# A change to a kernel

A Trainium2 kernel in raw Bass. Each change is traced through the code before it is run; then its result is given, and at the end why.

## The reference

~~~python
import numpy as np
import jax
import jax.numpy as jnp
def _softmax(x, axis=-1):
    return jax.nn.softmax(x, axis=axis)
def _gelu(x):
    return jax.nn.gelu(x, approximate=True)
def _silu(x):
    return jax.nn.silu(x)
def _sigmoid(x):
    return jax.nn.sigmoid(x)
def _layernorm(x, axis=-1, eps=1e-5):
    m = jnp.mean(x, axis=axis, keepdims=True)
    v = jnp.var(x, axis=axis, keepdims=True)
    return (x - m) / jnp.sqrt(v + eps)
def _scatter_add(tgt, idx, src, axis=0):
    return tgt.at[idx].add(src)
def _segment_sum(src, seg, n):
    return jax.ops.segment_sum(src, seg, n)
kernel_name = 'mk_adj_resnorm_d1_adj_256_fcae62'
def setup_inputs(seed: int = 0):
    np.random.seed(seed)
    _w = jnp.asarray
    def _rec_inputs():
        import jax
        import jax.numpy as jnp
        _gk = jax.random.key(seed)
        x = -0.0002928 + 1 * jax.random.normal(jax.random.fold_in(_gk, 1), (8, 2048, 256), jnp.float32)
        _a = jax.random.bernoulli(jax.random.fold_in(_gk, 2), 0.015625, (8, 2048, 2048))
        _a = jnp.logical_or(_a, jnp.swapaxes(_a, -1, -2))
        _a = jnp.logical_or(_a, jnp.eye(2048, dtype=bool))
        adj = _a.astype(jnp.int32)
        return x, adj
    x, adj = _rec_inputs()
    def _L0_gnn_setup():
        import jax, jax.numpy as jnp
        import numpy as np
        ALPHA = 0.2
        NEG_INF = -9000000000000000.0
        key = jax.random.key(seed)
        k1, k2, k3, k4 = jax.random.split(key, 4)
        B, N, D = (8, 2048, 256)
        h = jax.random.normal(k1, (B, N, D), dtype=jnp.float32)
        adj = jax.random.randint(k2, (B, N, N), 0, 2, dtype=jnp.int32)
        W = jax.random.normal(k3, (D, D), dtype=jnp.float32) * (1.0 / np.sqrt(D))
        a = jax.random.normal(k4, (2 * D, 1), dtype=jnp.float32) * 0.05
        return {'h': h, 'adj': adj, 'W': W, 'a': a}
    _L0_gnn_all = _L0_gnn_setup()
    _L0_gnn_in = {k: v for k, v in _L0_gnn_all.items() if k in ('W', 'a', )}
    del _L0_gnn_all
    return {
        "x": x,
        "adj": adj,
        "L0_gnn_W": _L0_gnn_in["W"],
        "L0_gnn_a": _L0_gnn_in["a"],
    }
def reference(x, adj, L0_gnn_W, L0_gnn_a):
    import jax
    import jax.numpy as jnp
    def _L0_gnn_ref(h, adj, W, a):
        import jax, jax.numpy as jnp
        import numpy as np
        ALPHA = 0.2
        NEG_INF = -9000000000000000.0
        Wh = jnp.einsum('bnd,od->bno', h, W)
        D = Wh.shape[-1]
        a1, a2 = (a[:D, 0], a[D:, 0])
        s1 = Wh @ a1
        s2 = Wh @ a2
        e = jax.nn.leaky_relu(s1[:, :, None] + s2[:, None, :], negative_slope=ALPHA)
        e = jnp.where(adj > 0, e, NEG_INF)
        attention = jax.nn.softmax(e, axis=-1)
        h_prime = jnp.einsum('bij,bjd->bid', attention, Wh)
        return h_prime
    x = _layernorm(x + _L0_gnn_ref(x, adj, L0_gnn_W, L0_gnn_a), axis=-1)
    return x
_drawn_inputs = setup_inputs
def setup_inputs(seed=0):
    import zlib
    import numpy as np
    out = dict(_drawn_inputs(seed))
    spreads = {}
    factors = {}
    for name, (base, spread) in spreads.items():
        noise = np.random.default_rng([zlib.crc32(name.encode()), seed]).standard_normal(out[name].shape)
        drawn = base * np.exp(spread * noise) if base else spread * noise
        out[name] = jnp.asarray(drawn.astype(out[name].dtype))
    for name, factor in factors.items():
        out[name] = (out[name] * factor).astype(out[name].dtype)
    return out
~~~

## The kernel

This version passes the check below. Parts that the changes do not touch are left out, as marked.

~~~python
import math
from contextlib import ExitStack
import concourse.bass as bass
from concourse import mybir
P = 128
ALPHA = 0.2
NEG_INF = -9.0e15
LN_EPS = 1e-5
SCORE_BOUND = 6.0
VAR_MIN, VAR_MAX = 1e-3, 256.0
XW_SCALE = 64.0
WH_SCALE = XW_SCALE * XW_SCALE
# ... lines 13 to 28 left out
QE, CE, DE = range(3)
NX = 3
# ... lines 31 to 39 left out
def gat_kernel(nc, x, adj, W, a, out):
    B, N, D = x.shape
    KB = D // P
    NT = N // P
    R = 4
    GR = R * P
    GN = N // GR
    TQ = 4
    QC = TQ * P
    DV = D + 1
    NM = NX + D
    NG = NM + 2
    STEPS = B * NT
    GROUPS = B * GN
# ... lines 54 to 57 left out
    s1_dram = nc.dram_tensor("s1_rows", [GROUPS, GR], F32, kind="Internal").ap()
    with ExitStack() as ctx:
        def sb(name, shape, dt=F32):
            return ctx.enter_context(nc.sbuf_tensor(name, shape, dt))
        def psum(name, shape, dt=F32):
            return ctx.enter_context(nc.psum_tensor(name, shape, dt))
        def sem(name):
            return ctx.enter_context(nc.semaphore(name))
        ident = sb("ident", [P, P])
# ... lines 67 to 70 left out
        adj_q = sb("adj_q", [P, TQ, R, QC], I32)
        mask = sb("mask", [P, N])
        w = sb("w", [P, 2, NT, GR])
        s1r = sb("s1r", [P, 2, GR])
        xg = sb("xg", [P, 2, R, D])
        xr = sb("xr", [P, 2, R, D])
        wt_hl = sb("wt_hl", [P, 2, KB, NM], F16)
        xT = sb("xT", [P, 2, 2, KB, P], F16)
        yb = sb("yb", [P, 2, R, D])
        dj = sb("dj", [P, 2])
        qc = sb("qc", [P, STEPS, 2])
        words = sb("words", [P, STEPS, 2])
        down = sb("down", [P, 4, 2])
# ... lines 84 to 91 left out
        code = sb("code", [P, 2, 2 * P], I32)
        bits = sb("bits", [P, 4], I32)
        consts = sb("consts", [P, 6])
        ok = sb("ok", [P, 2, R])
        all_ok = sb("all_ok", [P, 4])
        in_range = sb("in_range", [P, 2, STEPS, 2])
        verdict = sb("verdict", [P, 1], I32)
        ones = sb("ones", [P, P])
        g_st = sb("g_st", [P, 16])
        spare = sb("spare", [P, 4])
# ... lines 102 to 108 stand in the diff
        ident_ok = sem("ident_ok")
        wt_ps = sem("wt_ps")
        wt_ok = sem("wt_ok")
        consts_ok = sem("consts_ok")
        adj_in = [sem(f"adj_in{i}") for i in range(TQ)]
        x_in = [sem(f"x_in{i}") for i in range(2)]
        x_first = [sem(f"x_first{i}") for i in range(2)]
        xr_in = [sem(f"xr_in{i}") for i in range(2)]
        row_ps = sem("row_ps")
        s1_out = [sem(f"s1_out{i}") for i in range(2)]
        s1_in = [sem(f"s1_in{i}") for i in range(2)]
        stored = [sem(f"stored{i}") for i in range(2)]
        mask_ok = sem("mask_ok")
        folded = sem("folded")
        code_ok = sem("code_ok")
        codeT_ps = sem("codeT_ps")
        edges_ok = sem("edges_ok")
        w_ok = sem("w_ok")
        xT_ps = sem("xT_ps")
        xT_hi_ok = sem("xT_hi_ok")
        xT_ok = sem("xT_ok")
        wt_hi_ok = sem("wt_hi_ok")
        wt_lo_ok = sem("wt_lo_ok")
        wh_ps = sem("wh_ps")
        ext_ok = sem("ext_ok")
        dj_ok = sem("dj_ok")
        hi_ok = sem("hi_ok")
        lo_ok = sem("lo_ok")
        acc_ps = sem("acc_ps")
        words_ok = sem("words_ok")
        y_ok = sem("y_ok")
# ... lines 140 to 169 left out
        hi_chain = sem("hi_chain")
        U0, A0, B0 = 2, 1, 1
        g_x = xg[:, 0, 0]
        g_xT = s1r[:, 0, 0:KB * P].rearrange("p (k n) -> p k n", k=KB)
        g_wh = v[:].rearrange("p b t k d -> p (b t k d)").bitcast(F32)[:, 0:NT * NG].rearrange("p (t d) -> p t d", t=NT)
        g_adj = adj_q[:, 0].rearrange("p r j -> p (r j)")
        g_s2, g_m, g_e = [adj_q[:, i].rearrange("p r j -> p (r j)").bitcast(F32) for i in (1, 2, 3)]
        g_pT = w[:, 0].rearrange("p t q -> p (t q)")[:, 0:N].rearrange("p (t q) -> p t q", t=NT)
        g_xr, g_y, g_sq, g_out = xr[:, 0, 0], yb[:, 0, 0], yb[:, 0, 1], yb[:, 1, 0]
        g_ps_t = acc + [ps_c, ps_e]
        g_s2_dram = s1_dram.rearrange("(b g) c -> b (g c)", b=B)
        word_half = words[:].bitcast(F16).rearrange("p s (k h) -> p s k h", h=2)
        w_half = w[:].bitcast(F16).rearrange("p g t (i h) -> p g t h i", h=2)
        LOW, HIGH = 0, 1
        bytes_of = mask[:].bitcast(U8)
# ... lines 185 to 187 left out
        edge_bytes = ps_e[:].bitcast(U8)
        HI, LO = 0, 1
        block = ctx.enter_context(nc.Block())
        class At:
            def __init__(self, b, gp, gpar, c, par):
# ... lines 193 to 219 stand in the diff
            with nc.allow_non_contiguous_dma("512 words once"):
                sp.dma_start(a_sb[:], a.rearrange("(h c p) one -> p h (c one)", h=2, p=P)).then_inc(w_in, 16)
            def known(*values):
                for value in values:
                    if not isinstance(value, int):
                        sp.compute_val(value)
            def x_rows(X):
                return xf[bass.ds(X * GR, GR), :].rearrange("(c p) d -> p c d", p=P)
            def load_quad(X, c, masks):
                src = adjf[bass.ds(X * GR, GR), c * QC:(c + 1) * QC].rearrange("(p r) j -> p r j", r=R)
# ... lines 230 to 232 left out
            sp.dma_start(xg[:, 0], x_rows(0)).then_inc(x_in[0], 16)
            sp.dma_start(xg[:, 1], x_rows(1)).then_inc(x_in[1], 16)
            for i in range(2):
                sp.dma_start(xr[:, i], x_rows(2 + i)).then_inc(x_first[i], 16)
            for c in range(4):
                load_quad(0, c, 0)
            sp.wait_ge(xT_ps, 4)
            sp.dma_start(xg[:, 0], x_rows(4)).then_inc(x_in[0], 16)
            for c in range(3):
# ... lines 242 to 272 stand in the diff
                        k = b * NT + t
                        rows = xf[bass.ds(k * P, P), :]
                        known(k + 1, rows.offset * 4)
                        sp.wait_ge(g_xT_ps, k + 1)
                        sp.dma_start(g_x, rows).then_inc(g_x_in, 16)
                    row = g_s2_dram[bass.ds(b, 1), :]
                    known((b + 1) * NT + 1, row.offset * 4)
                    sp.wait_ge(g_wh_ok, (b + 1) * NT + 1)
# ... lines 281 to 285 left out
                    with sp.Fori(0, NT) as t:
                        k = b * NT + t
                        rows, arows, orows = xf[bass.ds(k * P, P), :], adjf[bass.ds(k * P, P), :], outf[bass.ds(k * P, P), :]
# ... lines 289 to 295 left out
                sp.wait_ge(g_stored, B * NT * 16 + 16)
            sp.wait_ge(verdict_ok, 1)
# ... lines 298 to 300 left out
        def _(pool):
            nc.gpsimd.memset(ident[:], 0.0).then_inc(ident_zero, 1)
            pool.wait_ge(ident_zero, 1)
            nc.gpsimd.affine_select(out=ident[:], in_=ident[:], compare_op=ALU.not_equal, fill=1.0, base=0,
# ... lines 305 to 324 stand in the diff
                    wait(pool, o_ok, s - 1)
                    wait(pool, pool_chain, s * K + 1)
                    nc.gpsimd.tensor_tensor(rs[:, i:i + 1], ve[:, i:i + 1], consts[:, 1:2], ALU.pow).then_inc(pool_chain, 1)
                    wait(pool, pool_chain, s * K + 2)
# ... lines 329 to 335 stand in the diff
            pe.wait_ge(w_in, 32)
            for kb in range(KB):
                for ob in range(KB):
                    mm = pe.transpose(acc[0][:, kb * D + ob * P:kb * D + (ob + 1) * P],
                                      w_sb[:, ob, kb * P:(kb + 1) * P], ident[:])
            mm.then_inc(acc_ps, A0)
            for kb in range(KB):
                for ob in range(KB):
                    mm = pe.matmul(acc[1][:, 2 * kb:2 * kb + 2], w_sb[:, ob, kb * P:(kb + 1) * P],
# ... lines 345 to 354 stand in the diff
                for i in range(2):
# ... lines 356 to 408 stand in the diff
                with pe.Fori(0, B) as b:
                    with pe.Fori(0, NT) as t:
# ... lines 411 to 417 stand in the diff
                        for kb in range(KB):
                            mm = pe.matmul(ps_w[0][:, 0:NG], g_xT[:, kb, :], wt[:, kb, :],
                                           start=(kb == 0), stop=(kb == KB - 1))
                        mm.then_inc(g_wh_ps, 1)
                    with pe.Fori(0, NT) as t:
                        k = b * NT + t
                        pe.wait_ge(g_p_ok, k + 1)
                        for j in range(NT):
                            mm = pe.transpose(g_ps_t[j // TQ][:, j % TQ * P:(j % TQ + 1) * P],
                                              g_e[:, j * P:(j + 1) * P], ident[:])
                        mm.then_inc(g_pT_ps, 1)
# ... lines 429 to 435 stand in the diff
            with pe.If(pe.value_load(verdict[0:1, 0:1], min_val=0, max_val=1) != 0):
                general()
        @block.scalar
        def _(act):
            act.wait_ge(consts_ok, 13)
            nc.scalar.activation(spare[:, 0:1], consts[:, 0:1], ACT.Exp)
            act.wait_ge(wt_ps, 1)
            nc.scalar.activation(wt[:, :, NX:NM], acc[0][:, 0:KB * D].rearrange("p (k o) -> p k o", k=KB), ACT.Copy)
            sc12 = acc[1][:, 0:2 * KB].rearrange("p (k o) -> p k o", k=KB)
# ... lines 445 to 456 stand in the diff
                group = at.G if last >= 0 else at.G - 1
                k = at.s - back + 1
                wait(act, rs_ok, k)
                nc.scalar.activation(yb[:, slot, c], yb[:, slot, c], ACT.Identity,
                                     bias=nb[:, c % 2:c % 2 + 1], scale=rs[:, c % 2:c % 2 + 1]).then_inc(o_ok, 1)
                if c == 3:
# ... lines 463 to 510 stand in the diff
            def general():
                with act.Fori(0, B * NT) as k:
                    act.wait_ge(g_e_ok, k + 1)
                    nc.scalar.activation(g_e, g_e, ACT.Exp, bias=g_st[:, 1:2],
                                         accum_out=g_st[:, 2:3]).then_inc(g_p_ok, 1)
                    act.wait_ge(g_var_ok, k + 1)
                    nc.scalar.activation(g_st[:, 12:13], g_st[:, 11:12], ACT.Sqrt).then_inc(g_std_ok, 1)
# ... lines 518 to 521 left out
        def _(dve):
# ... lines 523 to 526 left out
            nc.vector.memset(consts[:, 4:5], LOG_Q).then_inc(consts_ok, 1)
            nc.vector.memset(down[:], ROUND_DOWN).then_inc(consts_ok, 1)
            nc.vector.memset(consts[:, 5:6], -0.5).then_inc(consts_ok, 1)
            nc.vector.memset(bits[:, 0:1].bitcast(U8), 1).then_inc(consts_ok, 1)
            for k in range(1, 4):
                nc.vector.memset(bits[:, k:k + 1], k).then_inc(consts_ok, 1)
            for i in range(2):
                nc.vector.memset(ps_w[i][:, NM:NM + 1], WH_SCALE).then_inc(consts_ok, 1)
            nc.vector.memset(ok[:], 1.0).then_inc(stored[0], 16)
# ... lines 536 to 560 stand in the diff
                    i = self.i
                    wait(dve, acc_ps, self.k + A0)
                    self.rd = link(nc.vector.reciprocal(rd[:, i:i + 1], acc[i][:, D:DV]))
                def residual(self):
                    i, at = self.i, self.at
                    if self.c == 0:
                        wait(dve, xr_in[self.slot], 32 * at.b + 16 * at.gp + 16)
                        wait(dve, stored[self.slot], 32 * at.b + 16 * at.gp + 16)
# ... lines 569 to 588 left out
            def first_mask(slot):
                dve.wait_ge(adj_in[slot], 16)
                nc.vector.tensor_scalar(
                    bytes_of[:, slot * QC * R:(slot + 1) * QC * R].rearrange("p (j r) -> p r j", r=R),
                    adj_q[:, slot], 0, 1.0, ALU.is_gt, ALU.mult).then_inc(mask_ok, 1)
            def fold(pair, half):
                wait(dve, mask_ok, pair * 2 + 2)
                nc.vector.scalar_tensor_tensor(out=quarters[:, half, 0::2], in0=quarters[:, half, 1::2],
                                               scalar=bits[:, 1:2], in1=quarters[:, half, 0::2],
                                               op0=ALU.logical_shift_left, op1=ALU.bitwise_or).then_inc(folded, 1)
            def pack(pair, half):
                wait(dve, folded, pair + 1)
                wait(dve, codeT_ps, pair - 1)
                nc.vector.scalar_tensor_tensor(out=code[:, half], in0=quarters[:, half, 2],
                                               scalar=bits[:, 2:3], in1=quarters[:, half, 0],
                                               op0=ALU.logical_shift_left, op1=ALU.bitwise_or).then_inc(code_ok, 1)
            def unpack(c, pair, m):
                wait(dve, codeT_ps, pair + 1)
                wait(dve, w_ok, m)
                for i in range(2):
                    k = c % 2 * 2 + i
                    if k == 0:
                        last = nc.vector.tensor_scalar(edge_words[:, i], codeT[:, c // 2], bits[:, 0:1], None,
                                                       ALU.bitwise_and)
                    else:
                        last = nc.vector.tensor_scalar(edge_words[:, i], codeT[:, c // 2], bits[:, k:k + 1], bits[:, 0:1],
                                                       ALU.logical_shift_right, ALU.bitwise_and)
                last.then_inc(edges_ok, 1)
            def neighbours(c, first):
                wait(dve, words_ok, first + c + 1)
                return link(nc.vector.tensor_scalar(cq[:, c % 2], words[:, bass.ds((first + c) * TQ, TQ), 1],
                                                    1.0, None, ALU.mult))
            def weights(c, m, slot, quad):
                wait(dve, edges_ok, m + 1)
                wait(dve, dve_chain, quad)
                for j in range(TQ):
                    last = nc.vector.scalar_tensor_tensor(out=w[:, slot, c * TQ + j], in0=s1r[:, slot],
                                                          scalar=cq[:, c % 2, j:j + 1],
# ... lines 627 to 655 stand in the diff
                        rows.variance()
# ... lines 657 to 679 stand in the diff
            rows.moments()
            rows.variance()
            rows.check()
            flat = [in_range[:, i].rearrange("p s c -> p (s c)") for i in range(2)]
            nc.vector.memset(ones[:], 1.0).then_inc(ok_all_chain, 1)
            nc.vector.tensor_scalar(in_range[:, 0], qc[:], Q_MAX, None, ALU.is_lt).then_inc(ok_all_chain, 1)
            dve.wait_ge(ok_all_chain, 2)
            nc.vector.scalar_tensor_tensor(out=in_range[:, 1], in0=qc[:], scalar=Q_MIN, in1=in_range[:, 0],
                                           op0=ALU.is_gt, op1=ALU.mult).then_inc(ok_all_chain, 1)
# ... lines 689 to 695 left out
            nc.vector.tensor_scalar(verdict[:], ps_w[0][:, 0:1], P - 0.5, None, ALU.is_lt).then_inc(verdict_ok, 1)
            def general():
                CH = 11
                for i in range(2):
                    dve.wait_ge(stored[i], GROUPS // 2 * 16 + 16)
                for i, free in enumerate((g_xT_ps, g_wh_ok, g_mask_ok, g_res_ok)):
                    nc.vector.memset(g_st[:, i:i + 1], 0.0).then_inc(free, 1)
                nc.vector.memset(g_st[:, 4:5], 0.0).then_inc(g_stored, 16)
                with dve.Fori(0, B) as b:
# ... lines 705 to 711 stand in the diff
                          .then_inc(g_wh_ok, 1)
                    with dve.Fori(0, NT) as t:
                        k = b * NT + t
                        n = [0]
# ... lines 716 to 731 left out
                        nc.vector.tensor_scalar(g_st[:, 1:2], g_st[:, 0:1], -1.0, None, ALU.mult).then_inc(g_e_ok, 1)
                        dve.wait_ge(g_pT_ps, k + 1)
                        for j in range(NT // TQ):
                            cp = nc.vector.tensor_copy(g_pT[:, j * TQ:(j + 1) * TQ].rearrange("p t q -> p (t q)"),
                                                       g_ps_t[j][:])
                        cp.then_inc(g_pT_ok, 1)
                        dve.wait_ge(g_p_ok, k + 1)
# ... lines 739 to 745 stand in the diff
                        link(nc.vector.tensor_scalar(g_st[:, 10:11], g_st[:, 4:5], 1.0 / D, None, ALU.mult))
                        link(nc.vector.tensor_scalar(g_y, g_y, g_st[:, 10:11], None, ALU.subtract))
                        link(nc.vector.scalar_tensor_tensor(out=g_sq, in0=g_y, scalar=1.0 / D, in1=g_y,
                                                            op0=ALU.mult, op1=ALU.mult, accum_out=g_st[:, 5:6]))
                        nc.vector.tensor_scalar(g_st[:, 11:12], g_st[:, 5:6], LN_EPS, None, ALU.add).then_inc(g_var_ok, 1)
# ... lines 751 to 753 left out
                        nc.vector.tensor_scalar(g_out, g_y, g_st[:, 13:14], None, ALU.mult).then_inc(g_y_ok, 1)
# ... lines 755 to 774 left out
~~~

## The check

Each version is built for the chip and then run in the instruction-level simulator with its race detector on. The run must end, and the outputs must be finite and agree with the reference within bounds. A version can fail by a data race, a semaphore race, a deadlock, NaN or inf, wrong values, a read of memory that it has not written, or a refusal by the build. The simulator fills memory that was never written with NaN and refuses most reads of bytes that still belong to an earlier tile. The race detector takes semaphore waits and drains, with what follows from them, as order. Queue order serves between TensorE's matmuls and transposes, except in the row-tile case below; on another engine it does not order a compute instruction's write after an earlier compute instruction's read, whatever the distance. It also counts as data races, when nothing orders them, two engines on one PSUM bank and 32-partition quadrant, reads included; two matmuls from different row tiles of one tiling mode into one bank and quadrant; and two Pool instructions in which different Q7 cores both read or both write the same 16 partitions, the cores being counted from each operand's start partition. A wait on an engine's compute instruction covers its earlier compute instructions. Most reads of SBUF or PSUM bytes last written under another tensor's name are refused, padding included.

## Change 1, to the kernel above

~~~diff
--- before.py
+++ after.py
@@ -102,7 +102,7 @@
         ps_c = psum("ps_c", [P, 512])
         ps_e = psum("ps_e", [P, 512])
         acc = [psum(f"acc{i}", [P, 512]) for i in range(2)]
-        ps_x = psum("ps_x", [P, 512])
+        ps_x = [psum(f"ps_x{i}", [P, 512]) for i in range(2)]
         ps_w = [psum(f"ps_w{i}", [P, 512]) for i in range(2)]
         w_in = sem("w_in")
         ident_zero = sem("ident_zero")
@@ -193,27 +193,19 @@
                 self.b, self.gp, self.gpar, self.c, self.par = b, gp, gpar, c, par
                 self.G = b * GN + gp * 2 + gpar
                 self.s = self.G * 4 + c
-                last = isinstance(b, int) and isinstance(gp, int)
-                G = self.G if last else 0
-                self.main = not (last and self.G < 0)
-                self.after_first = not last or self.s > 0
-                self.proj = not last or G + 4 < GROUPS
-                self.xpose = not last or self.s + 17 < STEPS
-                self.s1_out = not last or -3 <= G < GROUPS - 3
-                self.split = not last or 0 <= G < GROUPS - 1
-                self.row = last and self.s == -11
-                self.first_masks = {-12: 1, -11: 2, -7: 3, -4: 4}.get(self.s) if last else None
-                self.first_fold = {-10: 0, -4: 1}.get(self.s) if last else None
-                self.first_pair = {-9: 0, -3: 1}.get(self.s) if last else None
-                self.first_quad = {-9: 0, -6: 1, -3: 2, -1: 3}.get(self.s) if last else None
-                self.fold = c % 2 == 1 and (not last or TQ <= self.s + 5 < STEPS)
-                self.mask = not last or TQ <= self.s + 7 < STEPS
+                self.after_first = self.s > 0
+                self.proj = self.G + 4 < GROUPS
+                self.xpose = self.s + 17 < STEPS
+                self.s1_out = self.G < GROUPS - 3
+                self.split = self.G < GROUPS - 1
+                self.fold = c % 2 == 1 and self.s + 5 < STEPS
+                self.mask = self.s + 7 < STEPS
         def wait(eng, s, value):
             if not isinstance(value, int) or value > 0:
                 eng.wait_ge(s, value)
-        def run(eng, group):
-            for g in range((B + 1) * GN):
-                group(g // GN - 1, g % GN // 2, g % 2, (g // GN + 1) % 2)
+        def run(group):
+            for g in range(GROUPS):
+                group(g // GN, g % GN // 2, g % 2, g // GN % 2)
         @block.sync
         def _(sp):
             sp.dma_start(w_sb[:], W.rearrange("(c p) k -> p c k", p=P)).then_inc(w_in, 16)
@@ -242,31 +234,25 @@
                 load_quad(1, c, c + 1)
             def group(b, gp, gpar, par):
                 G = b * GN + gp * 2 + gpar
-                static = isinstance(G, int)
-                if not static or -1 <= G < GROUPS - 2:
+                if -1 <= G < GROUPS - 2:
                     src = s1_dram[bass.ds(G + 2, 1), :].broadcast_to([P, GR])
-                    known(src.offset * 4, 32 * b + 16 * gp + 32, G * 4 + 4)
                     wait(sp, s1_out[gpar], 32 * b + 16 * gp + 32)
                     wait(sp, w_ok, G * 4 + 4)
                     sp.dma_start(s1r[:, gpar], src).then_inc(s1_in[gpar], 16)
-                if not static or 0 <= G <= GROUPS - 5:
-                    src = x_rows(min(G + 5, GROUPS - 1) if static else G + 5)
-                    known(G * 4 + 16, src.offset * 4)
+                if 0 <= G < GROUPS - 5:
                     wait(sp, xT_ps, G * 4 + 16)
-                    sp.dma_start(xg[:, (gpar + 1) % 2], src).then_inc(x_in[(gpar + 1) % 2], 16)
+                    sp.dma_start(xg[:, (gpar + 1) % 2], x_rows(G + 5)).then_inc(x_in[(gpar + 1) % 2], 16)
                 for c in range(4):
                     X, slot = (G + 2, 3) if c == 0 else (G + 3, c - 1)
-                    if not static or G >= -1 and X < GROUPS:
+                    if X < GROUPS:
                         load_quad(X, slot, G * 4 + c + 8)
-                    if c == 1 and (not static or -1 <= G < GROUPS - 1):
-                        src = x_rows(G + 1)
-                        known(src.offset * 4, G * 4 + B0)
+                    if c == 1 and G < GROUPS - 1:
                         wait(sp, bn_ok, G * 4 + B0)
-                        if static and G < 1:
+                        if G < 1:
                             sp.wait_ge(xT_ps, G * 4 + 16)
-                        sp.dma_start(xr[:, (gpar + 1) % 2], src).then_inc(xr_in[(gpar + 1) % 2], 16)
-            for g in range((B + 1) * GN):
-                group(g // GN - 1, g % GN // 2, g % 2, (g // GN + 1) % 2)
+                        sp.dma_start(xr[:, (gpar + 1) % 2], x_rows(G + 1)).then_inc(xr_in[(gpar + 1) % 2], 16)
+            group(-1, 1, 1, 1)
+            run(group)
             def general():
                 with sp.Fori(0, B) as b:
                     with sp.Fori(0, NT) as t:
@@ -305,20 +291,20 @@
                                     pattern=[[-1, P]], channel_multiplier=1).then_inc(ident_ok, 1)
             pool.wait_ge(consts_ok, 13)
             K = 3
+            def four_words(X):
+                wait(pool, ext_ok, X * 4 + 4)
+                four = qc[:, bass.ds(X * 4, 4), :]
+                nc.gpsimd.tensor_tensor(word_half[:, bass.ds(X * 4, 4), :, HIGH], four,
+                                        down[:], ALU.mult).then_inc(hi_chain, 1)
+                wait(pool, hi_chain, X + 1)
+                nc.gpsimd.tensor_tensor(word_half[:, bass.ds(X * 4, 4), :, LOW], four,
+                                        word_half[:, bass.ds(X * 4, 4), :, HIGH],
+                                        ALU.subtract).then_inc(words_ok, 1)
             def group(b, gp, gpar, par):
                 for c in range(4):
                     at = At(b, gp, gpar, c, par)
                     if c == 2 and at.proj:
-                        wait(pool, ext_ok, at.G * 4 + 20)
-                        four = qc[:, bass.ds(at.G * 4 + 16, 4), :]
-                        nc.gpsimd.tensor_tensor(word_half[:, bass.ds(at.G * 4 + 16, 4), :, HIGH], four,
-                                                down[:], ALU.mult).then_inc(hi_chain, 1)
-                        wait(pool, hi_chain, at.G + 5)
-                        nc.gpsimd.tensor_tensor(word_half[:, bass.ds(at.G * 4 + 16, 4), :, LOW], four,
-                                                word_half[:, bass.ds(at.G * 4 + 16, 4), :, HIGH],
-                                                ALU.subtract).then_inc(words_ok, 1)
-                    if not at.main:
-                        continue
+                        four_words(at.G + 4)
                     i, s = c % 2, at.s
                     wait(pool, bn_ok, s + 1 + B0)
                     nc.gpsimd.tensor_tensor(ve[:, i:i + 1], mv[:, gpar, c, 1:2], consts[:, 0:1], ALU.add).then_inc(pool_chain, 1)
@@ -329,7 +315,9 @@
                     nc.gpsimd.tensor_tensor(nm[:, i:i + 1], mv[:, gpar, c, 0:1], rs[:, i:i + 1], ALU.mult).then_inc(pool_chain, 1)
                     wait(pool, pool_chain, s * K + 3)
                     nc.gpsimd.tensor_tensor(nb[:, i:i + 1], consts[:, 2:3], nm[:, i:i + 1], ALU.subtract).then_inc(rs_ok, 1)
-            run(pool, group)
+            for X in range(GN):
+                four_words(X)
+            run(group)
         @block.tensor
         def _(pe):
             pe.wait_ge(ident_ok, 1)
@@ -345,10 +333,23 @@
                                    a_sb[:, :, ob], start=(ob == 0), stop=(ob == KB - 1))
             mm.then_inc(wt_ps, 1)
             PARTS = ((0, 0), (1, 0), (0, 1))
-            def x_tile(u, rows=xg):
+            def x_tile(n, u, rows):
                 for kb in range(KB):
-                    mm = pe.transpose(ps_x[:, kb * P:(kb + 1) * P], rows[:, u // 4, u % 4, kb * P:(kb + 1) * P], ident[:])
+                    mm = pe.transpose(ps_x[n % 2][:, kb * P:(kb + 1) * P], rows[:, u // 4, u % 4, kb * P:(kb + 1) * P], ident[:])
                 mm.then_inc(xT_ps, 1)
+            def project(i):
+                for kb in range(KB):
+                    for xp, wp in PARTS:
+                        mm = pe.matmul(ps_w[i][:, 0:NM], xT[:, i, xp, kb, :], wt_hl[:, wp, kb, :],
+                                       start=(kb == 0 and xp + wp == 0), stop=(kb == KB - 1 and wp == 1))
+                mm.then_inc(wh_ps, 1)
+            def aggregate(c, gpar, par, tiles):
+                for t in tiles:
+                    out, rows = acc[c % 2][:, 0:DV], slice(c * P, (c + 1) * P)
+                    pe.matmul(out, w_half[:, gpar, t, HIGH, rows], v[:, par, t, HI, 0:DV], start=(t == 0), stop=False)
+                    pe.matmul(out, w_half[:, gpar, t, HIGH, rows], v[:, par, t, LO, 0:DV], start=False, stop=False)
+                    mm = pe.matmul(out, w_half[:, gpar, t, LOW, rows], v[:, par, t, HI, 0:DV], start=False, stop=(t == NT - 1))
+                return mm
             def code_pair(pair, half, unpacked):
                 wait(pe, code_ok, pair + 1)
                 wait(pe, edges_ok, unpacked)
@@ -356,53 +357,64 @@
                     mm = pe.transpose(ps_c[:, (half * 2 + i) * P:(half * 2 + i + 1) * P],
                                       code[:, half, i * P:(i + 1) * P].bitcast(F32), ident[:])
                 mm.then_inc(codeT_ps, 1)
-            pe.wait_ge(x_in[0], 16)
-            x_tile(0)
-            pe.wait_ge(wt_lo_ok, 1)
+            def first_batch():
+                pe.wait_ge(x_in[0], 16)
+                x_tile(0, 0, xg)
+                x_tile(1, 1, xg)
+                pe.wait_ge(wt_lo_ok, 1)
+                for n in range(NT):
+                    pe.wait_ge(xT_ok, n + 1)
+                    u = n + 2
+                    if u <= NT:
+                        if u % 4 == 0:
+                            wait(pe, *((x_in[1], 16), (x_first[0], 16), (x_first[1], 16), (x_in[0], 32))[u // 4 - 1])
+                        x_tile(u, u % 8, xr if 8 <= u < NT else xg)
+                    wait(pe, lo_ok, n - 1)
+                    project(n % 2)
+                    if n == 5:
+                        pe.wait_ge(words_ok, 1)
+                        for i in range(TQ):
+                            mm = pe.transpose(acc[0][:, i * P:(i + 1) * P], words[:, i, 0:1].broadcast_to([P, P]), ident[:])
+                        mm.then_inc(row_ps, 1)
+                        code_pair(0, 0, 0)
+                    if n in (8, 11, 15):
+                        quad = (8, 11, 15).index(n)
+                        if n == 8:
+                            pe.wait_ge(s1_in[0], 16)
+                        pe.wait_ge(w_ok, quad + 1)
+                        pe.wait_ge(lo_ok, quad * TQ + TQ)
+                        for c in range(2):
+                            aggregate(c, 0, 0, range(quad * TQ, quad * TQ + TQ))
+                    if n == 10:
+                        code_pair(1, 1, 2)
+            first_batch()
             def group(b, gp, gpar, par):
                 for c in range(4):
                     at = At(b, gp, gpar, c, par)
                     s, G, n, m = at.s, at.G, at.s + 16, at.s + 4
-                    if at.split and c % 2 == 0:
-                        code_pair(at.G * 2 + 2 + c // 2, c // 2, m)
+                    if at.split and c % 2 == 0 and s > 0:
+                        code_pair(G * 2 + 2 + c // 2, c // 2, m)
                     if at.xpose or at.proj:
-                        wait(pe, xT_ok, n + 1)
+                        pe.wait_ge(xT_ok, n + 1)
                     if at.xpose:
-                        first = isinstance(n, int) and 2 * TQ <= n + 1 < NT
-                        if c == 3 and isinstance(n, int) and n + 1 < NT:
-                            wait(pe, x_first[n // 4 - 1] if first else x_in[1], 16)
-                        elif c == 3:
-                            wait(pe, x_in[(gpar + 1) % 2], 32 * at.b + 16 * at.gp + 16 * ((gpar + 5) // 2))
-                        x_tile((gpar * 4 + c + 1) % 8, xr if first else xg)
+                        if c == 3:
+                            wait(pe, x_in[(gpar + 1) % 2], 32 * b + 16 * gp + 16 * ((gpar + 5) // 2))
+                        x_tile(n + 1, (gpar * 4 + c + 1) % 8, xg)
                     if at.proj:
-                        wait(pe, lo_ok, n - 1)
-                        for kb in range(KB):
-                            for xp, wp in PARTS:
-                                mm = pe.matmul(ps_w[c % 2][:, 0:NM], xT[:, c % 2, xp, kb, :], wt_hl[:, wp, kb, :],
-                                               start=(kb == 0 and xp + wp == 0), stop=(kb == KB - 1 and wp == 1))
-                        mm.then_inc(wh_ps, 1)
-                    if at.row:
-                        pe.wait_ge(words_ok, 1)
-                        for i in range(TQ):
-                            mm = pe.transpose(acc[0][:, i * P:(i + 1) * P], words[:, i, 0:1].broadcast_to([P, P]), ident[:])
-                        mm.then_inc(row_ps, 1)
-                    if at.first_pair is not None:
-                        code_pair(at.first_pair, at.first_pair, at.first_pair * 2)
-                    if at.main:
-                        wait(pe, y_ok, s - 1 + U0)
-                        out = acc[c % 2][:, 0:DV]
-                        for t in range(NT):
-                            if c == 0 and t % TQ == 0:
-                                wait(pe, w_ok, G * 4 + t // TQ + 1)
-                                wait(pe, lo_ok, at.b * NT + t + TQ)
-                            mm = pe.matmul(out, w_half[:, gpar, t, HIGH, c * P:(c + 1) * P], v[:, par, t, HI, 0:DV],
-                                           start=(t == 0), stop=False)
-                            mm = pe.matmul(out, w_half[:, gpar, t, HIGH, c * P:(c + 1) * P], v[:, par, t, LO, 0:DV],
-                                           start=False, stop=False)
-                            mm = pe.matmul(out, w_half[:, gpar, t, LOW, c * P:(c + 1) * P], v[:, par, t, HI, 0:DV],
-                                           start=False, stop=(t == NT - 1))
-                        mm.then_inc(acc_ps, 1)
-            run(pe, group)
+                        pe.wait_ge(lo_ok, n - 1)
+                        project(c % 2)
+                    wait(pe, y_ok, s - 1 + U0)
+                    for q in range(4):
+                        if s < 2 and q < 3:
+                            continue
+                        if s == 0 and q == 3:
+                            code_pair(2, 0, 4)
+                        if c == 0:
+                            pe.wait_ge(w_ok, G * 4 + q + 1)
+                            pe.wait_ge(lo_ok, b * NT + q * TQ + TQ)
+                        mm = aggregate(c, gpar, par, range(q * TQ, q * TQ + TQ))
+                    mm.then_inc(acc_ps, 1)
+            run(group)
             pe.wait_ge(ok_all, 1)
             pe.matmul(ps_w[0][:, 0:1], ones[:], all_ok[:, 2:3], start=True, stop=True).then_inc(ok_ps, 1)
             def general():
@@ -411,7 +423,7 @@
                         k = b * NT + t
                         pe.wait_ge(g_x_in, (k + 1) * 16)
                         for kb in range(KB):
-                            mm = pe.transpose(ps_x[:, kb * P:(kb + 1) * P], g_x[:, kb * P:(kb + 1) * P], ident[:])
+                            mm = pe.transpose(ps_x[0][:, kb * P:(kb + 1) * P], g_x[:, kb * P:(kb + 1) * P], ident[:])
                         mm.then_inc(g_xT_ps, 1)
                         pe.wait_ge(g_xT_ok, k + 1)
                         pe.wait_ge(g_wh_ok, k + 1)
@@ -429,7 +441,7 @@
                         pe.wait_ge(g_pT_ok, k + 1)
                         pe.wait_ge(g_res_ok, k + 1)
                         for j in range(NT):
-                            mm = pe.matmul(ps_x[:, 0:D], g_pT[:, j, :], g_wh[:, j, NX:NM],
+                            mm = pe.matmul(ps_x[0][:, 0:D], g_pT[:, j, :], g_wh[:, j, NX:NM],
                                            start=(j == 0), stop=(j == NT - 1))
                         mm.then_inc(g_o_ps, 1)
             pe.wait_ge(verdict_ok, 1)
@@ -445,12 +457,39 @@
             for col, h, f in ((QE, 0, ALPHA - 1), (CE, 1, 1 - ALPHA), (DE, 1, ALPHA), (NM + S2, 1, 1.0), (NM + S1, 0, 1.0)):
                 last = nc.scalar.activation(wt[:, :, col:col + 1], sc12[:, :, h:h + 1], ACT.Copy, scale=f)
             last.then_inc(wt_ok, 1)
-            act.wait_ge(xT_ps, 1)
-            nc.scalar.activation(xT[:, 0, 0], ps_x[:, 0:KB * P].rearrange("p (k o) -> p k o", k=KB), ACT.Copy,
-                                 scale=XW_SCALE)\
-              .then_inc(xT_hi_ok, 1)
+            def x_high(n):
+                act.wait_ge(xT_ps, n + 1)
+                wait(act, wh_ps, n - 1)
+                nc.scalar.activation(xT[:, n % 2, 0], ps_x[n % 2][:, 0:KB * P].rearrange("p (k o) -> p k o", k=KB),
+                                     ACT.Copy, scale=XW_SCALE).then_inc(xT_hi_ok, 1)
+            def values(n):
+                i, bank = n % 2, ps_w[n % 2]
+                act.wait_ge(wh_ps, n + 1)
+                wait(act, lo_ok, n - 1)
+                nc.scalar.activation(dj[:, i:i + 1], bank[:, DE:DE + 1], ACT.Exp,
+                                     scale=1 / WH_SCALE, bias=consts[:, 3:4]).then_inc(dj_ok, 1)
+                nc.scalar.activation(qc[:, n], bank[:, QE:CE + 1],
+                                     ACT.Exp, scale=1 / WH_SCALE, bias=consts[:, 4:5]).then_inc(ext_ok, 1)
+                act.wait_ge(dj_ok, n + 1)
+                nc.scalar.activation(v[:, n // NT % 2, n % NT, HI, 0:DV], bank[:, NX:NX + DV], ACT.Identity,
+                                     scale=dj[:, i:i + 1]).then_inc(hi_ok, 1)
+            def store_row(X):
+                act.wait_ge(words_ok, X + 1)
+                with nc.allow_non_contiguous_dma("512 words"):
+                    act.dma_start(s1_dram[bass.ds(X, 1), :].rearrange("o (c p) -> p (o c)", p=P),
+                                  words[:, bass.ds(X * 4, 4), 0]).then_inc(s1_out[X % 2], 16)
+            def mask_quad(q):
+                slot = q % TQ
+                act.wait_ge(adj_in[slot], (q // TQ + 1) * 16)
+                wait(act, code_ok, (q - TQ) // 2 + 1)
+                act.wait_ge(mask_ok, q)
+                nc.scalar.activation(
+                    bytes_of[:, slot * QC * R:(slot + 1) * QC * R].rearrange("p (j r) -> p r j", r=R),
+                    adj_q[:, slot], ACT.Sign, bias=consts[:, 5:6]).then_inc(mask_ok, 1)
+            x_high(0)
             act.wait_ge(wt_ok, 1)
             nc.scalar.activation(wt_hl[:, 0], wt[:, :, 0:NM], ACT.Copy, scale=XW_SCALE).then_inc(wt_hi_ok, 1)
+            x_high(1)
             def normalise(at, back=1):
                 last = at.c - back
                 slot, c = (at.gpar, last) if last >= 0 else (1 - at.gpar, 3)
@@ -463,48 +502,35 @@
                     wait(act, o_ok, k)
                     act.dma_start(outf[bass.ds(group * GR, GR), :].rearrange("(c p) d -> p c d", p=P),
                                   yb[:, slot]).then_inc(stored[slot], 16)
+            def first_batch():
+                for n in range(NT):
+                    if n + 2 <= NT:
+                        x_high(n + 2)
+                    values(n)
+                    if n == 5:
+                        act.wait_ge(row_ps, 1)
+                        nc.scalar.activation(s1r[:, 0], acc[0][:], ACT.Copy).then_inc(s1_in[0], 16)
+                    if n in (8, 12):
+                        store_row(n // 4 - 1)
+                    if n in (5, 8, 12, 14, 15):
+                        mask_quad((5, 8, 12, 14, 15).index(n) + 2)
+            first_batch()
             def group(b, gp, gpar, par):
                 for c in range(4):
                     at = At(b, gp, gpar, c, par)
-                    s, n, i = at.s, at.s + 16, c % 2
-                    t = at.gp * 8 + gpar * 4 + c
-                    bank = ps_w[i]
+                    s, n = at.s, at.s + 16
                     if at.xpose:
-                        wait(act, xT_ps, n + 2)
-                        wait(act, wh_ps, n)
-                        nc.scalar.activation(xT[:, 1 - i, 0], ps_x[:, 0:KB * P].rearrange("p (k o) -> p k o", k=KB),
-                                             ACT.Copy, scale=XW_SCALE).then_inc(xT_hi_ok, 1)
+                        x_high(n + 1)
                     if c == 1 and at.s1_out:
-                        wait(act, words_ok, at.G + 4)
-                        wait(act, s1_in[1 - gpar], 32 * at.b + 16 * at.gp + 16 * ((gpar + 1) // 2) + 16)
-                        with nc.allow_non_contiguous_dma("512 words"):
-                            act.dma_start(s1_dram[bass.ds(at.G + 3, 1), :].rearrange("o (c p) -> p (o c)", p=P),
-                                          words[:, bass.ds(at.G * 4 + 12, 4), 0]).then_inc(s1_out[1 - gpar], 16)
-                    if at.row:
-                        act.wait_ge(row_ps, 1)
-                        nc.scalar.activation(s1r[:, 0], acc[0][:], ACT.Copy).then_inc(s1_in[0], 16)
+                        wait(act, s1_in[1 - gpar], 32 * b + 16 * gp + 16 * ((gpar + 1) // 2) + 16)
+                        store_row(at.G + 3)
                     if at.proj:
-                        wait(act, wh_ps, n + 1)
-                        wait(act, lo_ok, n - 1)
-                        nc.scalar.activation(dj[:, i:i + 1], bank[:, DE:DE + 1], ACT.Exp,
-                                             scale=1 / WH_SCALE, bias=consts[:, 3:4]).then_inc(dj_ok, 1)
-                        nc.scalar.activation(qc[:, bass.ds(n, 1), :].rearrange("p o d -> p (o d)"), bank[:, QE:CE + 1],
-                                             ACT.Exp, scale=1 / WH_SCALE, bias=consts[:, 4:5]).then_inc(ext_ok, 1)
-                        wait(act, dj_ok, n + 1)
-                        vt = v[:, 1 - par, bass.ds(t, 1), :, :].rearrange("p o k d -> p (o k) d")
-                        nc.scalar.activation(vt[:, HI, 0:DV], bank[:, NX:NX + DV], ACT.Identity,
-                                             scale=dj[:, i:i + 1]).then_inc(hi_ok, 1)
+                        values(n)
                     if at.mask:
-                        slot = (c + 3) % TQ
-                        wait(act, adj_in[slot], (at.G + (c + 7) // TQ + 1) * 16)
-                        wait(act, code_ok, at.G * 2 + (c + 3) // 2 + 1)
-                        wait(act, mask_ok, s + 7)
-                        nc.scalar.activation(
-                            bytes_of[:, slot * QC * R:(slot + 1) * QC * R].rearrange("p (j r) -> p r j", r=R),
-                            adj_q[:, slot], ACT.Sign, bias=consts[:, 5:6]).then_inc(mask_ok, 1)
-                    if at.main and at.after_first:
+                        mask_quad(s + 7)
+                    if at.after_first:
                         normalise(at)
-            run(act, group)
+            run(group)
             normalise(At(B - 1, 1, 1, 3, 1), back=0)
             for i in range(2):
                 act.wait_ge(stored[i], GROUPS // 2 * 16 + 16)
@@ -536,25 +562,32 @@
             nc.vector.memset(mv[:], 1.0).then_inc(bn_ok, B0)
             nc.vector.memset(spare[:, 1:2], 0.0).then_inc(stored[1], 16)
             nc.vector.memset(spare[:, 2:3], 0.0).then_inc(y_ok, U0)
+            nc.vector.memset(spare[:, 0:1], 0.0).then_inc(s1_out[0], 16)
             chain = Count()
             def link(ins):
                 ins.then_inc(dve_chain, 1)
                 return chain.add()
-            def x_low(i, k):
-                wait(dve, xT_hi_ok, k + 1)
-                nc.vector.scalar_tensor_tensor(out=xT[:, i, 1],
-                                               in0=ps_x[:, 0:KB * P].rearrange("p (k o) -> p k o", k=KB),
-                                               scalar=XW_SCALE, in1=xT[:, i, 0],
+            def x_low(n):
+                dve.wait_ge(xT_hi_ok, n + 1)
+                nc.vector.scalar_tensor_tensor(out=xT[:, n % 2, 1],
+                                               in0=ps_x[n % 2][:, 0:KB * P].rearrange("p (k o) -> p k o", k=KB),
+                                               scalar=XW_SCALE, in1=xT[:, n % 2, 0],
                                                op0=ALU.mult, op1=ALU.subtract).then_inc(xT_ok, 1)
-            dve.wait_ge(consts_ok, 13)
-            x_low(0, 0)
+            def value_low(n):
+                i, vt = n % 2, v[:, n // NT % 2, n % NT]
+                dve.wait_ge(hi_ok, n + 1)
+                nc.vector.scalar_tensor_tensor(out=vt[:, LO, 0:DV], in0=ps_w[i][:, NX:NX + DV],
+                                               scalar=dj[:, i:i + 1], in1=vt[:, HI, 0:DV],
+                                               op0=ALU.mult, op1=ALU.subtract).then_inc(lo_ok, 1)
+            x_low(0)
             dve.wait_ge(wt_hi_ok, 1)
             nc.vector.scalar_tensor_tensor(out=wt_hl[:, 1], in0=wt[:, :, 0:NM], scalar=XW_SCALE, in1=wt_hl[:, 0],
                                            op0=ALU.mult, op1=ALU.subtract).then_inc(wt_lo_ok, 1)
+            x_low(1)
             class Finish:
                 def __init__(self, at, back=1):
                     last = at.c - back
-                    self.on = at.after_first and at.main
+                    self.on = at.after_first
                     self.slot, self.c = (at.gpar, last) if last >= 0 else (1 - at.gpar, 3)
                     self.at, self.k, self.i = at, at.s - back + 1, self.c % 2
                 def divisor(self):
@@ -627,29 +660,49 @@
                                                           in1=edge_bytes[:, j * GR:(j + 1) * GR],
                                                           op0=ALU.max, op1=ALU.mult)
                 last.then_inc(w_ok, 1)
+            def first_quad(q):
+                quad = neighbours(q, 0)
+                unpack(q, q // 2, q)
+                dve.wait_ge(s1_in[0], 16)
+                weights(q, q, 0, quad)
+            def first_batch():
+                for n in range(NT):
+                    if n + 2 <= NT:
+                        x_low(n + 2)
+                    value_low(n)
+                    if n == 2:
+                        first_mask(0)
+                    if n == 4:
+                        first_mask(1)
+                        fold(0, 0)
+                        pack(0, 0)
+                    if n == 9:
+                        fold(1, 1)
+                        pack(1, 1)
+                    if n == 15:
+                        fold(2, 0)
+                        pack(2, 0)
+                    if n in (5, 8, 12, 15):
+                        first_quad((5, 8, 12, 15).index(n))
+            first_batch()
             def group(b, gp, gpar, par):
-                static = isinstance(b, int) and isinstance(gp, int)
-                G = b * GN + gp * 2 + gpar
                 for c in range(4):
                     at = At(b, gp, gpar, c, par)
-                    s, n, m, i = at.s, at.s + 16, at.s + 4, c % 2
-                    t = at.gp * 8 + gpar * 4 + c
+                    s, n, m = at.s, at.s + 16, at.s + 4
                     rows = Finish(at)
-                    if at.first_masks:
-                        first_mask(at.first_masks - 1)
+                    pair = at.G * 2 + (c + 5) // 2
                     if rows.on:
                         rows.divisor()
                     if at.fold:
-                        fold(at.G * 2 + (c + 5) // 2, (c + 5) // 2 % 2)
+                        fold(pair, pair % 2)
                     if at.xpose:
-                        x_low(1 - i, n + 1)
+                        x_low(n + 1)
                     if at.fold:
-                        pack(at.G * 2 + (c + 5) // 2, (c + 5) // 2 % 2)
+                        pack(pair, pair % 2)
                     if rows.on:
                         rows.residual()
                     if at.split:
-                        first = (at.b + (at.gp if gpar else 0)) * GN if not static else (at.G + 1) // GN * GN
-                        quad = neighbours(c, first)
+                        quad = neighbours(c, (at.G + 1) // GN * GN)
                         unpack(c, at.G * 2 + 2 + c // 2, m)
                     if rows.on:
                         rows.moments()
@@ -657,23 +710,11 @@
                         rows.check()
                     if at.split:
                         if c == 0:
-                            wait(dve, s1_in[1 - gpar], 32 * at.b + 16 * at.gp + 16 * ((gpar + 1) // 2) + 16)
+                            wait(dve, s1_in[1 - gpar], 32 * b + 16 * gp + 16 * ((gpar + 1) // 2) + 16)
                         weights(c, m, 1 - gpar, quad)
                     if at.proj:
-                        vt = v[:, 1 - par, bass.ds(t, 1), :, :].rearrange("p o k d -> p (o k) d")
-                        wait(dve, hi_ok, n + 1)
-                        nc.vector.scalar_tensor_tensor(out=vt[:, LO, 0:DV], in0=ps_w[i][:, NX:NX + DV],
-                                                       scalar=dj[:, i:i + 1], in1=vt[:, HI, 0:DV],
-                                                       op0=ALU.mult, op1=ALU.subtract).then_inc(lo_ok, 1)
-                    if at.first_fold is not None:
-                        fold(at.first_fold, at.first_fold)
-                        pack(at.first_fold, at.first_fold)
-                    if at.first_quad is not None:
-                        quad = neighbours(at.first_quad, 0)
-                        unpack(at.first_quad, at.first_quad // 2, at.first_quad)
-                        wait(dve, s1_in[0], 16)
-                        weights(at.first_quad, at.first_quad, 0, quad)
-            run(dve, group)
+                        value_low(n)
+            run(group)
             rows = Finish(At(B - 1, 1, 1, 3, 1), back=0)
             rows.divisor()
             rows.residual()
@@ -705,7 +746,7 @@
                     with dve.Fori(0, NT) as t:
                         k = b * NT + t
                         dve.wait_ge(g_xT_ps, k + 2)
-                        nc.vector.tensor_copy(g_xT, ps_x[:, 0:KB * P].rearrange("p (k o) -> p k o", k=KB))\
+                        nc.vector.tensor_copy(g_xT, ps_x[0][:, 0:KB * P].rearrange("p (k o) -> p k o", k=KB))\
                           .then_inc(g_xT_ok, 1)
                         dve.wait_ge(g_wh_ps, k + 1)
                         nc.vector.tensor_copy(g_wh[:, bass.ds(t, 1), :].rearrange("p o d -> p (o d)"), ps_w[0][:, 0:NG])\
@@ -739,7 +780,7 @@
                         link(nc.vector.reciprocal(g_st[:, 3:4], g_st[:, 2:3]))
                         dve.wait_ge(g_o_ps, k + 1)
                         dve.wait_ge(g_xr_in, (k + 1) * 16)
-                        nc.vector.scalar_tensor_tensor(out=g_y, in0=ps_x[:, 0:D], scalar=g_st[:, 3:4], in1=g_xr,
+                        nc.vector.scalar_tensor_tensor(out=g_y, in0=ps_x[0][:, 0:D], scalar=g_st[:, 3:4], in1=g_xr,
                                                        op0=ALU.mult, op1=ALU.add, accum_out=g_st[:, 4:5])\
                           .then_inc(g_res_ok, 1)
                         dve.wait_ge(g_res_ok, k + 2)
~~~

### Trace

1. Hunks in order.
   - PSUM: `ps_x` becomes two banks.
   - `At`, `run`, `wait`: warm-up flags go; the loop covers g = 0..31 only.
   - SP: warm-up trips are replaced by `group(-1, 1, 1, 1)`; waits on `s1_out`, `xT_ps`, `w_ok`, `bn_ok` are kept.
   - Pool: `four_words(X)` for X = 0..3, then groups.
   - PE: `x_tile(n, u, rows)`, `project`, `aggregate`, `first_batch`, split waits in the group.
   - General path: `ps_x[0]`.
   - ACT: `x_high`, `values`, `store_row`, `mask_quad`, `first_batch`.
   - DVE: a new memset on `spare[:, 0:1]` raising `s1_out[0]` by 16; `dve.wait_ge(consts_ok, 13)` removed; `x_low`, `value_low`, `first_quad`, `first_batch`.

2. PSUM space. `ps_c`, `ps_e`, `acc` x2, `ps_x` x2, `ps_w` x2 make eight tensors of 512 fp32, 2 KiB each. The Trainium skill's PSUM page gives 8 banks of 2 KiB per partition, so the printed tensors fit exactly.

3. Can `x_tile` overwrite a `ps_x` bank still being read? Tile n uses bank n%2, last read by `x_high(n-2)` and `x_low(n-2)`. Tiles 0 and 1 have no earlier reader. In `first_batch`, trip n waits `xT_ok` n+1 before tile n+2, and `x_low(n)` gives exactly n+1. Trip 0: value 1, tile 2, bank 0. Trip 14: value 15, tile 16. Trip 15 makes no tile. Group s=0: n=16, wait 17, tile 17, where 16 would be enough. Closed by `pe.wait_ge(xT_ok, n + 1)`.

4. `xT` slots. `x_high(n)` waits `wh_ps` n-1, which is `project(n-2)` done; `x_low(n)` follows through `xT_hi_ok`. `ps_w[i]` is reused by `project(n)` after `lo_ok` n-1, so `value_low(n-2)` is done, and behind it `hi_ok` and the earlier ACT reads. `dj` slot reuse has the same `lo_ok` wait. `v` index `n // NT % 2` for n = 16..31 is 1, the half the b=0 aggregates do not use.

5. Does `first_batch` deadlock?
   - n=5: PE waits `words_ok` 1, needing `ext_ok` 4 from ACT `values(3)`. PE then raises `row_ps`, ACT fills `s1r` and raises `s1_in[0]`, and DVE `first_quad(0)` goes on. `code_pair(0,0,0)` needs `code_ok` 1, from DVE trip 4.
   - n=8: PE needs `w_ok` 1, from DVE trip 5.
   - n=10: `code_pair(1,1,2)` needs `code_ok` 2 (trip 9) and `edges_ok` 2 (DVE trip 8).
   - n=11: `w_ok` 2, DVE trip 8, whose `unpack(1, 0, 1)` needs only `codeT_ps` 1.
   - n=15: `w_ok` 3, DVE trip 12, with `words_ok` 3 from `ext_ok` 12.
   - ACT masks: q=2 at 5, q=3 at 8, q=4 at 12 (`code_ok` 1), q=5 at 14 (`code_ok` 1), q=6 at 15 (`code_ok` 2). DVE `fold(1)` at 9 needs `mask_ok` 4, and `fold(2)` at 15 needs 6.

   Every wait looks back, so no cycle appears.

6. Accumulation. Quads 0 to 2 for c = 0 and 1 run early into `acc[0]` and `acc[1]`, separate banks, with `start` at t=0 only. At s=0 and s=1 only q=3 runs, with `stop` at t=15. The row transpose into `acc[0]` at n=5 is read by ACT before `s1_in[0]`, for which PE waits at n=8. Each sum holds all 16 tiles.

7. `s1_out` counts. Row 0 is no longer stored, and the memset stands in for its 16. `group(-1,1,1,1)` waits `s1_out[1]` >= -32+16+32 = 16, the store of row 1. G=0 waits `s1_out[0]` >= 32, memset plus row 2. The numbers agree.

8. Removed `dve.wait_ge(consts_ok, 13)`. It ordered DVE's own memsets of `bits` before their use as scalars. Is that order lost? ACT begins with `act.wait_ge(consts_ok, 13)` and later raises `xT_hi_ok` in `x_high(0)`; DVE waits for that in `x_low(0)` before any `fold` or `unpack`. The memsets are ordered through ACT, so this suspicion closes.

9. The new memset: `nc.vector.memset(spare[:, 0:1], 0.0).then_inc(s1_out[0], 16)`. Does anything else touch column 0 of `spare`? ACT runs `act.wait_ge(consts_ok, 13)` followed by `nc.scalar.activation(spare[:, 0:1], consts[:, 0:1], ACT.Exp)`. Both write the same four bytes on 128 partitions. The neighbouring placeholder memsets use columns 1 and 2, which ACT's warm-up does not touch.

10. Is there an order between these two writes? Printed `consts_ok` increments on DVE: column 4, `down`, column 5, `bits` byte, `bits` 1..3 and two `ps_w` memsets make nine; the other four must stand elsewhere, and lines 523-526 are left out. The last printed ones precede `memset(ok)`, `memset(mv)`, the two other `spare` memsets and then this one. ACT's wait thus covers DVE only up to the `ps_w` memsets, and the new memset comes later. In the other direction, DVE's first wait on ACT's work is `xT_hi_ok` in `x_low(0)`, after the memset. Its increment goes to `s1_out[0]`, for which only SP waits, long after ACT's write. The overview page of the Trainium skill says engines run in parallel and synchronize only through semaphores, so the pair is unordered in both directions.

11. Weighing. The handshakes of steps 3 to 8 close with exact counts. The write pair on `spare[:, 0:1]` is at the very start of the kernel, unconditional, and unordered on every schedule. The value is harmless, since nothing printed reads it, but the detector counts two writes from two engines. The forecast is a data race reported there.

Verdict before the run: it fails with a data race (chance of passing: 4 in 100).

### Result

The version failed with a data race.

~~~text
RaceCondition: Single-core race (core 0)
WRITE(spare) without proper synchronization with prior op WRITE(spare) which is Activation instruction #1, but this WRITE is only synchronized with Activation instructions through #0.
Prior Instruction I-10101 : ACT Activation wait:S[consts_ok]>=13 out=[dt.float32@spare_set:[[4, 128], [1, 1]]] in=[dt.float32@consts_set:[[6, 128], [1, 1]], 0, 1, 0] func=ActivationFunctionType.Exp 
Current Instruction I-12221 : DVE Memset out=[dt.float32@spare_set:[[4, 128], [1, 1]]] mode=Const constant=0  update:S[s1_out0]+=16
~~~

## Trying a fix

Steps 9 and 10 found it: prior I-10101 is ACT's Exp write of `spare[:, 0:1]`, current I-12221 the new DVE memset raising `s1_out0` by 16. The count is needed; the repair moves its write to bytes untouched then. A `g_st` column serves only the late general path.

~~~diff
--- before.py
+++ after.py
@@ -563,5 +563,5 @@
             nc.vector.memset(spare[:, 1:2], 0.0).then_inc(stored[1], 16)
             nc.vector.memset(spare[:, 2:3], 0.0).then_inc(y_ok, U0)
-            nc.vector.memset(spare[:, 0:1], 0.0).then_inc(s1_out[0], 16)
+            nc.vector.memset(g_st[:, 15:16], 0.0).then_inc(s1_out[0], 16)
             chain = Count()
             def link(ins):
~~~

The memset keeps its 16 on `s1_out[0]`, so SP's wait for 32 at G = 0 still counts it and row 2. Printed uses of `g_st` reach column 13 at most and stand in the general path, behind the verdict; a left-out startup use of column 15 is unlikely. No space is added. The larger risk is a second fault in the reordered first batch that this early race hid, though its handshakes recount without a gap. Chance of passing: 84 in 100.

The patched version passed the check.

The run confirms the cure: the two writes now touch different bytes, and the 16 on `s1_out[0]` stays; the patched version was not run on a chip. No order is added, and no overlap or part of the change is given up. "A `g_st` column serves only the late general path" holds for the printed lines; that column 15 is free at startup rested on left-out ones. No other printed place needs mending.

## Why change 1 failed

The rule that decides the case comes from the Trainium skill's overview: engines run in parallel and synchronize only through semaphores. Before the change, the 16 came from the store of row 0, and the printed DVE placeholders wrote columns 1 and 2 of `spare`, so column 0 was left to ScalarE.

On a chip the order would be equally open, but no printed line reads `spare`, so either surviving value would be harmless. By the printed code only the checker objects; the chip was not run.

The trace in hindsight. Steps 9 and 10 decided it and hold: the shared column, then the missing order in both directions.

One detail in step 5 is false: "needs only `codeT_ps` 1". `unpack(1, 0, 1)` also has `wait(dve, w_ok, m)` with m = 1; `first_quad(0)` in DVE trip 5 supplies it, so the absence of a cycle stands.

Recounted and holding: eight PSUM tensors, nine printed `consts_ok` increments, and 16 and 32 on `s1_out`. In step 10 the place of the other four `consts_ok` increments rests on left-out lines. The patched version keeps the handshakes of steps 3 to 8, which settles those doubts for the simulator only. The trace named no second fault, and the run showed none.

To carry over. When a placeholder instruction is added only to raise a semaphore, check its output bytes against every other read or write of them, real or dummy, and look for what orders each overlapping pair, such as a semaphore wait or a drain.
